# A change to a kernel

A Trainium2 kernel in raw Bass. Each change is traced through the code before it is run; then its result is given, and at the end why.

## The inputs

From the reference program:

~~~python
kernel_name = 'mk_adaln_d1_jaxref_r4_29dfa2'
~~~

The reference program's inputs, by name, type and shape:

~~~text
L0_attn_x: float32 [2, 2048, 256]
L0_attn_Wq: float32 [256, 1024]
L0_attn_bq: float32 [1024]
L0_attn_Wk: float32 [256, 1024]
L0_attn_bk: float32 [1024]
L0_attn_Wv: float32 [256, 1024]
L0_attn_bv: float32 [1024]
L0_attn_Wo: float32 [1024, 256]
L0_attn_bo: float32 [256]
L0_ffn_wqkv: float32 [2, 256, 1536]
L0_ffn_q_scale: float32 [2, 64]
L0_ffn_k_scale: float32 [2, 64]
L0_ffn_wo: float32 [2, 512, 256]
L0_ffn_ln_g: float32 [2, 256]
L0_ffn_ln_b: float32 [2, 256]
L0_ffn_w1: float32 [2, 256, 1364]
L0_ffn_b1: float32 [2, 1364]
L0_ffn_w2: float32 [2, 682, 256]
L0_ffn_b2: float32 [2, 256]
L0_c: float32 [2, 256]
L0_wmod: float32 [256, 1536]
~~~

## The kernel

This version passes the check below. Parts that the changes do not touch are left out, as marked.

~~~python
from contextlib import ExitStack
import numpy as np
import concourse.bass as bass
from concourse import mybir
F32 = mybir.dt.float32
F32R = mybir.dt.float32r
BF16 = mybir.dt.bfloat16
ALU = mybir.AluOpType
ACT = mybir.ActivationFunctionType
AX_X = mybir.AxisListType.X
P = 128
B, N, D = 2, 2048, 256
HALVES = D // P
T = 512
CHUNKS = N // T
EPS = 1e-5
HEADS, DH = 16, 64
# ... lines 18 to 41 left out
LAYERS, LHEADS, WIN = 2, 8, 128
INNER = LHEADS * DH
LPAIRS = LHEADS // 2
WINDOWS = N // WIN
ALL_WINDOWS = B * WINDOWS
ALL_CHUNKS = B * CHUNKS
ITEMS = 2
SLOTS = 4
WGROUPS = WINDOWS // SLOTS
SPLIT_AT = WINDOWS - SLOTS
MASKS = 3
# ... lines 53 to 82 left out
def adaln_block(nc, x, Wq, bq, Wk, bk, Wv, bv, Wo, bo, wqkv, q_scale, k_scale, wo, ln_g, ln_b, w1, b1, w2, b2,
            c_in, wmod, eye, rot, masks, out):
    ctx = ExitStack()
    with ctx, nc.allow_non_contiguous_dma(reason="small per-feature vectors, a feature a partition"):
        def sb(name, shape, dt=F32, at=ctx):
            return at.enter_context(nc.sbuf_tensor(name, shape, dt))
        def sem(name):
            return ctx.enter_context(nc.semaphore(name))
        xT = sb("xT", [P, B, HALVES, N])
        identf = sb("identf", [P, P])
        ones_ln = sb("ones_ln", [P, P])
        ones = sb("ones", [P, DH])
        mod = sb("mod", [P, 12, B])
# ... lines 96 to 101 left out
        epst = sb("epst", [P, 1])
# ... lines 103 to 112 left out
        wqkv_h = [sb(f"w{n}_h", [P, HALVES, T], F32R) for n in "qkv"]
# ... lines 114 to 127 left out
        wqk_h = [sb(f"wqk{s}", [P, HALVES, 3 * DH], at=att) for s in range(2)]
# ... lines 129 to 131 left out
        prob = [sb(f"prob{i}", [P, 2 * T], at=att) for i in range(PRING)]
        acc_p = [sb(f"accp{i}", [P, 2 * T], at=att) for i in range(CP)]
        acc_d = [sb(f"accd{i}", [P, 2 * T], at=att) for i in range(CP)]
        o_raw = [sb(f"o_raw{i}", [P, T], at=att) for i in range(CP)]
        oT = sb("oT", [P, N], at=att)
        mx4 = sb("mx4", [P, 2, KT // 2, CHUNKS], at=att)
# ... lines 138 to 154 left out
        att.close()
        ffn = ExitStack()
        xf = sb("xf", [P, HALVES, B * (N + 1)], at=ffn)
        raw = ExitStack()
        wqkv_l = sb("wqkv_l", [P, HALVES, 3 * INNER], at=raw)
        raw.close()
        wqkv_low = sb("wqkv_low", [P, HALVES, 3 * INNER], F32R, at=ffn)
        wo_l = sb("wo_l", [P, LPAIRS, D], at=ffn)
        raw = ExitStack()
        w1_l = sb("w1_l", [P, HALVES, 2 * HID], at=raw)
        w2_l = sb("w2_l", [P, HT, D], at=raw)
# ... lines 166 to 171 stand in the diff
        vec_b = sb("vec_b", [P, HALVES], at=ffn)
        vec_b1 = sb("vec_b1", [P, 2, HT], at=ffn)
        vec_b2 = sb("vec_b2", [P, HALVES], at=ffn)
        rot_l = sb("rot_l", [P, WINDOWS, 4, DH], at=ffn)
        scales = sb("scales", [P, 4, DH], at=ffn)
        mask_b = sb("mask_b", [P, MASKS, 2 * WIN], BF16, at=ffn)
        identb = sb("identb", [P, P], BF16, at=ffn)
        q_l = [sb(f"q_l{i}", [P, LPAIRS, WIN], at=ffn) for i in range(2)]
        both = ExitStack()
        hc_h = [sb(f"hc_h{i}", [P, HALVES, WIN], F32R, at=both) for i in range(2)]
        hc_l = [sb(f"hc_l{i}", [P, HALVES, WIN], F32R, at=both) for i in range(2)]
        qk_u = sb("qk_u", [P, 2 * INNER], at=both)
        qk_w = sb("qk_w", [P, 2 * INNER], at=both)
        ssq = sb("ssq", [P, 2 * LHEADS], at=both)
        ssc = sb("ssc", [P, 2 * LHEADS], at=both)
        rnorm = sb("rnorm", [P, 2 * LHEADS], at=both)
        k_l = sb("k_l", [P, LPAIRS, SLOTS, WIN], at=both)
# ... lines 189 to 194 stand in the diff
        oL = sb("oL", [P, LPAIRS, WIN], at=both)
        both.close()
        hn_h = [sb(f"hn_h{i}", [P, HALVES, T], F32R, at=ffn) for i in range(2)]
        hn_l = [sb(f"hn_l{i}", [P, HALVES, T], F32R, at=ffn) for i in range(2)]
        gl = [sb(f"gl{i}", [P, T], at=ffn) for i in range(2)]
        uf = [sb(f"uf{i}", [P, T], at=ffn) for i in range(2)]
        ug_h = [sb(f"ug_h{i}", [P, T], F32R, at=ffn) for i in range(3)]
        ug_l = [sb(f"ug_l{i}", [P, T], F32R, at=ffn) for i in range(3)]
        x_sum = sb("x_sum", [P, T], at=ffn)
        ffn.close()
        psum = ctx.enter_context(nc.psum_tensor("psum", [P, 8, T], F32))
        QK_B, V_B, OL_B, NORM_AT = 4, 6, 7, 2
        S_BANK, O_BANK, M_BANK = 0, 4, 5
        id_in, c_raw, wm_in, bo_in = sem("id_in"), sem("c_raw"), sem("wm_in"), sem("bo_in")
        x0_in, x1_in = [sem(f"x0_in{q}") for q in range(QUADS)], sem("x1_in")
        sum_ok, neg_ok, sq_ok, var_ok, rs_ok, h0_ok = (sem(n) for n in ("sum_ok", "neg_ok", "sq_ok", "var_ok", "rs_ok", "h0_ok"))
        neg1_ok, sq1_ok, var1_ok, rs1_ok, h1_ok = (sem(n) for n in ("neg1_ok", "sq1_ok", "var1_ok", "rs1_ok", "h1_ok"))
        ht_full, ht_dve, ht_act = sem("ht_full"), sem("ht_dve"), sem("ht_act")
        vv_full, vv_ok, bo_full, gabo_ok, xt_full, xt_ok = (sem(n) for n in ("vv_full", "vv_ok", "bo_full", "gabo_ok", "xt_full", "xt_ok"))
        pm_full, pm_free, pm_turn, pm_neg = sem("pm_full"), sem("pm_free"), sem("pm_turn"), sem("pm_neg")
        cst = sem("cst")
        su_a, su_p, su_d = sem("su_a"), sem("su_p"), sem("su_d")
        bar = sem("bar")
# ... lines 218 to 223 stand in the diff
        pj_full, pj_hi, pj_dup, pj_dve = sem("pj_full"), sem("pj_hi"), sem("pj_dup"), sem("pj_dve")
        kl_in = [sem(f"kl_in{s}") for s in range(2)]
        ring_full, ring_free = sem("ring_full"), sem("ring_free")
        s_full, exp_done, pv_done = sem("s_full"), sem("exp_done"), sem("pv_done")
        pool_sum, dve_sum = sem("pool_sum"), sem("dve_sum")
        o_free, oT_ready = sem("o_free"), sem("oT_ready")
        mx_red, mrow = sem("mx_red"), sem("mrow")
        rcp_ok = sem("rcp_ok")
        ot_full, ot_tok = sem("ot_full"), sem("ot_tok")
        stored = [sem(f"stored{i}") for i in range(4)]
        mask_f_view = lp[:, 0:MASKS, :]
        tok_out = [lpT[:, i].rearrange("p s n -> p (s n)") for i in range(4)]
        lw_in, l1_in, msk_in, msk_ok = sem("lw_in"), sem("l1_in"), sem("msk_in"), sem("msk_ok")
        rot_ok, zp_ok = sem("rot_ok"), sem("zp_ok")
        hc_ok, qk_full, vl_full, sq_done, ss_done, rn_done = (sem(n) for n in ("hc_ok", "qk_full", "vl_full", "sq_done", "ss_done", "rn_done"))
        ru_done, rot_done, qkT_full, qkT_read, vl_read, pc_done = (sem(n) for n in ("ru_done", "rot_done", "qkT_full", "qkT_read", "vl_read", "pc_done"))
        ls_full, lneg_done, lexp_done, lrcp_done, lp_done = (sem(n) for n in ("ls_full", "lneg_done", "lexp_done", "lrcp_done", "lp_done"))
        lpT_full, lpT_read, ol_full, ol_read, lo_full, lo_read = (sem(n) for n in ("lpT_full", "lpT_read", "ol_full", "ol_read", "lo_full", "lo_read"))
        ag_full, gelu_done, ug_done, y_read = (sem(n) for n in ("ag_full", "gelu_done", "ug_done", "y_read"))
        hc_hi, wa_hi, wa_lo = sem("hc_hi"), sem("wa_hi"), sem("wa_lo")
        w_hi, w_lo, hn_hi, ug_hi, ug_lo, down_done = (sem(n) for n in ("w_hi", "w_lo", "hn_hi", "ug_hi", "ug_lo", "down_done"))
        fin_ok = sem("fin_ok")
        block = ctx.enter_context(nc.Block())
        PH_ATT, PH_LN2, PH_L0 = 0, 1, 2
        PH_STORE = PH_L0 + 2 * LAYERS
# ... lines 249 to 259 left out
        def head_order(which, hh):
# ... lines 261 to 266 left out
            for g in range(GROUPS):
                upto = placed[g] if maxima else 0
                done = (placed[g - 1] if g else 0) if maxima else 0
# ... lines 270 to 293 left out
        def places(kind, j, hh):
# ... lines 295 to 314 left out
        def place(which, hh, kind):
# ... lines 316 to 337 left out
        LW_L = 16 * 10
# ... lines 339 to 343 left out
        def sum_mean(pe, n, done):
            pe.wait_ge(ln_c, n + 1)
            pe.wait_ge(x_summed, done)
            pe.matmul(psum[:, 0, :], ones_ln[:], x_sum[:], start=True, stop=True).then_inc(ln_mu, 1)
        def sum_variance(pe, n, par, done):
            pe.wait_ge(sq_summed, done)
            pe.wait_ge(ln_sd, n + 1)
            pe.matmul(psum[:, 1, :], ones_ln[:], lns[par][:, 0, :], start=True, stop=True).then_inc(ln_var, 1)
        def ln_mean(pe, n, src):
            pe.wait_ge(ln_c, n + 1)
            for h in range(HALVES):
                mm = pe.matmul(psum[:, 0, :], ones_ln[:], src(h), start=(h == 0), stop=(h == HALVES - 1))
            mm.then_inc(ln_mu, 1)
        def ln_variance(pe, n, par):
            pe.wait_ge(ln_sq, n + 1)
            pe.wait_ge(ln_sd, n + 1)
            for h in range(HALVES):
                mm = pe.matmul(psum[:, 1, :], ones_ln[:], lns[par][:, h, :], start=(h == 0), stop=(h == HALVES - 1))
            mm.then_inc(ln_var, 1)
        def ln_square(act, n, par):
            act.wait_ge(ln_c, n + 2)
            act.wait_ge(ln_var, n + 1)
            act.activation(lns[par][:], lnc[par][:], ACT.Square).then_inc(ln_sq, 1)
        def ln_deviation(act, n, par):
            act.wait_ge(ln_var, n + 3)
            act.wait_ge(ln_done, n + 1)
            act.activation(lnr[par][:], psum[:, 1, :], ACT.Sqrt, bias=epst[:, 0:1]).then_inc(ln_sd, 1)
        def ln_centre(dve, n, par, src):
            dve.wait_ge(ln_mu, n + 1)
            dve.wait_ge(ln_done, n + 1)
            for h in range(HALVES):
                op = dve.tensor_tensor(lnc[par][:, h, :], src(h), psum[:, 0, :], ALU.subtract)
            op.then_inc(ln_c, 1)
        def ln_inverse(dve, n, par):
            dve.wait_ge(ln_sd, n + 2)
            dve.wait_ge(ln_sq, n + 1)
            dve.reciprocal(lnr[par][:], lnr[par][:]).then_inc(ln_r, 1)
        def ln_gain(dve, n, par, gain):
            dve.wait_ge(ln_r, n * 3 + 1)
            for h in range(HALVES):
                dve.scalar_tensor_tensor(lnc[par][:, h, :], lnc[par][:, h, :], gain(h), lnr[par][:],
                                         ALU.mult, ALU.mult).then_inc(ln_r, 1)
            dve.wait_ge(ln_r, n * 3 + 3)
        def ln_scale(dve, n, par, dst, gain, shift):
            ln_inverse(dve, n, par)
            ln_gain(dve, n, par, gain)
            for h in range(HALVES):
                op = dve.tensor_scalar(dst(h), lnc[par][:, h, :], shift(h), None, ALU.add)
            op.then_inc(ln_done, 1)
        def xt(place):
            b, c = place
# ... lines 395 to 420 stand in the diff
        def window_at(b, i, r, ahead=0):
            if isinstance(i, int):
                return divmod(b * WINDOWS + i * SLOTS + r + ahead, WINDOWS)
            return b, i * SLOTS + r + ahead
        def windows_left(b, i, r):
            return ALL_WINDOWS - 1 - (b * WINDOWS + i * SLOTS + r) if isinstance(i, int) else SLOTS
        def opens_batch(b, i, r, ahead=0):
            return isinstance(i, int) and window_at(b, i, r, ahead)[1] == 0
        def windows(eng, prologue, body):
            prologue()
            for b in range(B):
                for r in range(SLOTS):
                    body(b, 0, r)
                with eng.Fori(1, WGROUPS - 1) as i:
                    for r in range(SLOTS):
                        body(b, i, r)
                for r in range(SLOTS):
# ... lines 438 to 447 left out
        def split_part(b, i, r):
            k = b * WINDOWS + i * SLOTS + r - SPLIT_AT if isinstance(i, int) else -1
            return k if 0 <= k < PARTS else None
        @block.sync
        def _(sp):
            sp.dma_start(identf[:], eye).then_inc(id_in, 16)
# ... lines 454 to 456 left out
            for q in range(QUADS):
                sp.dma_start(x_quads[0][q], x[0, q * T:(q + 1) * T, :].rearrange("(t p) d -> p t d", p=P)).then_inc(x0_in[q], 16)
            def load_head(hexpr, s):
                cols = slice(hexpr * DH, hexpr * DH + DH) if isinstance(hexpr, int) else bass.ds(hexpr * DH, DH)
                for i, w in enumerate((Wq, Wk, Wq)):
                    sp.dma_start(wqk_h[s][:, :, i * DH:(i + 1) * DH], w[:, cols].rearrange("(h p) n -> p h n", p=P)).then_inc(w_in[s], 16)
# ... lines 463 to 486 left out
            def pair(p, behind, hp, following, which):
# ... lines 488 to 498 left out
                if which != FIRST:
                    sp.wait_ge(ring_full, OFF_RING + rb + place(which, 0, "out") + 1)
# ... lines 501 to 511 left out
            for q in range(QUADS):
                sp.dma_start(x_quads[1][q], x[1, q * T:(q + 1) * T, :].rearrange("(t p) d -> p t d", p=P)).then_inc(x1_in, 16)
# ... lines 514 to 531 left out
            sp.dma_start(mask_f_view, masks).then_inc(msk_in, 16)
            def load_attention(l):
                at_l = slice(l, l + 1) if isinstance(l, int) else bass.ds(l, 1)
                sp.dma_start(rot_l[:], rot.rearrange("(w p) t d -> p w t d", p=P)).then_inc(lw_in, 16)
                for h in range(HALVES):
                    sp.dma_start(wqkv_l[:, h, :], wqkv[at_l, h * P:(h + 1) * P, :].rearrange("o p n -> (o p) n")).then_inc(lw_in, 16)
                sp.dma_start(wo_l[:], wo[at_l].rearrange("o (k p) n -> p (o k) n", p=P)).then_inc(lw_in, 16)
                for j, v in ((0, q_scale), (2, k_scale)):
                    row = v[at_l, :]
                    sp.dma_start(scales[:, j, :], row.broadcast_to([P, DH])).then_inc(lw_in, 16)
                    for o in range(2):
                        sp.dma_start(scales[:, j + 1, o * 32:(o + 1) * 32], row[:, (1 - o) * 32:(2 - o) * 32].broadcast_to([P, 32])).then_inc(lw_in, 16)
            def load_mlp(l):
# ... lines 545 to 555 left out
                for dst, src in ((vec_g, ln_g), (vec_b, ln_b), (vec_b2, b2)):
                    sp.dma_start(dst[:], src[at_l, :].rearrange("o (h p) -> p (o h)", p=P)).then_inc(l1_in, 16)
# ... lines 558 to 579 left out
        def _(pool):
# ... lines 581 to 589 left out
            for e in range(2):
                pool.memset(one[e * DH:e * DH + 1, :].bitcast(F32), 1.0).then_inc(cst, 1)
# ... lines 592 to 594 left out
            def inverse_deviation(b, q):
                at = slice(4 * q, 4 * q + 4)
                pool.tensor_tensor(st_rs[:, b, at], st_var[:, b, at], minus_half[:, 0:1].broadcast_to([P, 4]), ALU.pow).then_inc((rs_ok, rs1_ok)[b], 1)
# ... lines 598 to 600 left out
            for q in range(QUADS):
                at = slice(4 * q, 4 * q + 4)
                pool.wait_ge(sq1_ok, 4 * (q + 1))
                pool.tensor_scalar(st_var[:, 1, at], st_ssq[:, 1, at], 1.0 / D, EPS, ALU.mult, ALU.add).then_inc(var1_ok, 1)
# ... lines 605 to 607 left out
                for t in range(4):
                    i = 4 * q + t
                    op = pool.tensor_scalar(h_quads[1][q][:, t, :], x_quads[1][q][:, t, :], st_neg[:, 1, i:i + 1], st_rs[:, 1, i:i + 1], ALU.add, ALU.mult)
                op.then_inc(h1_ok, 1)
            def head_sums(G):
                for cp in range(CP):
                    for i, kt in enumerate(POOL_SEQ):
                        n = G * (CP * POOL_OPS) + OFF_POOL + cp * POOL_OPS + i
                        pool.wait_ge(pool_sum, n)
                        if kt == JOIN:
                            pool.wait_ge(dve_sum, G * (CP * DVE_OPS) + OFF_DVE + (cp + 1) * DVE_OPS)
                            pool.tensor_tensor(acc_p[cp][:], acc_p[cp][:], acc_d[cp][:], ALU.add).then_inc(pool_sum, 1)
                            continue
                        pool.wait_ge(exp_done, G * STEPS + cp * KT + kt + 1)
                        first = acc_p[cp] if i else prob[SUM_POOL[0] % PRING]
                        pool.tensor_tensor(acc_p[cp][:], first[:], prob[kt % PRING][:], ALU.add).then_inc(pool_sum, 1)
            with pool.Fori(0, ALL_PAIRS) as p:
# ... lines 625 to 630 stand in the diff
                def inverse_norm(n):
                    pool.wait_ge(ss_done, n * 2 + 2)
                    pool.tensor_tensor(rnorm[:], ssc[:], minus_half[:, 0:1].broadcast_to([P, 2 * LHEADS]), ALU.pow).then_inc(rn_done, 1)
                def scale_probs(n, it):
                    pool.wait_ge(lrcp_done, n * ITEMS + it + 1)
                    hs = slice(it * IH, (it + 1) * IH)
                    pool.tensor_tensor(lp[:, hs, :], lp[:, hs, :], lrcp[:, hs].unsqueeze(2).broadcast_to([P, IH, 2 * WIN]), ALU.mult).then_inc(lp_done, 1)
# ... lines 638 to 641 left out
                def split_low(k):
                    pool.wait_ge(w_hi, l * PARTS + k + 1)
                    pool.tensor_tensor(weight_part(k, w1_low, w2_low), weight_part(k, w1_l, w2_l), weight_part(k, w1_h, w2_h), ALU.subtract).then_inc(w_lo, 1)
                def pool_window(b, i, r):
                    n, left, part = n0 + b * WINDOWS + i * SLOTS + r, windows_left(b, i, r), split_part(b, i, r)
# ... lines 647 to 651 left out
                    if part is not None:
                        split_low(part)
                windows(pool, pool_prologue, pool_window)
                phase_end(pool, PH_L0 + l * 2)
                def gated_low(k, t, size):
                    pool.wait_ge(ug_hi, k + 1)
                    pool.wait_ge(ug_lo, k + 2)
                    pool.tensor_tensor(ug_l[t % 3][0:size, :], uf[t % 2][0:size, :], ug_h[t % 3][0:size, :], ALU.subtract).then_inc(ug_lo, 1)
                def shifted_sum(c):
                    pool.wait_ge(ln_mu, MLP_N[l] + c)
                    lo, hi = (xf[:, h, columns(c // CHUNKS, c % CHUNKS * T, T, shifted=h)] for h in range(HALVES))
                    pool.tensor_tensor(x_sum[:], lo, hi, ALU.add).then_inc(x_summed, 1)
                def square_sum(c):
                    pool.wait_ge(ln_sq, MLP_N[l] + c + 1)
# ... lines 666 to 668 left out
                for c in range(ALL_CHUNKS):
# ... lines 670 to 678 left out
        def _(act):
# ... lines 680 to 683 left out
            def centred_squares(b, q):
                for t in range(4):
# ... lines 686 to 688 left out
                    act.activation(squares[b][:, i % 2, :], x_quads[b][q][:, t, :], ACT.Square, bias=st_neg[:, b, i:i + 1], accum_out=st_ssq[:, b, i:i + 1]).then_inc((sq_ok, sq1_ok)[b], 1)
            def next_means(q):
                if q == 0:
                    act.wait_ge(x1_in, 16 * QUADS)
                for t in range(4):
# ... lines 694 to 696 left out
                    act.activation(copies[:, i % 2, :], x_quads[1][q][:, t, :], ACT.Copy, scale=-1.0 / D, accum_out=st_neg[:, 1, i:i + 1]).then_inc(neg1_ok, 1)
# ... lines 698 to 700 left out
            def project(G, s, bank=S_BANK):
                for i in range(QK_ITEMS):
# ... lines 703 to 707 left out
                    act.activation(kh[s][k, cols], ps[k], ACT.Identity, bias=bqk_h[s][k, e:e + 1]).then_inc(pj_hi, 1)
                    act.wait_ge(pj_hi, G * QK_ITEMS + i + 1)
                    act.activation(kh[s][q, cols], kh[s][k, cols], ACT.Copy).then_inc(pj_dup, 1)
# ... lines 711 to 720 left out
            for q in range(QUADS):
                act.wait_ge(ht_full, HALVES * q + 2)
                act.activation(hT[:, 1, q * T:(q + 1) * T], psum[:, HALVES * (q % 2) + 1, :], ACT.Identity, bias=mod[:, 1, 0:1], scale=mod[:, 3, 0:1]).then_inc(ht_act, 1)
            project(0, 0, 4)
            project(1, 1)
            for i in range(V_ITEMS):
                act.wait_ge(vv_full, i + 1)
                act.activation(vv[:, i * V_TILES:(i + 1) * V_TILES, :], psum[:, i, :].rearrange("p (t d) -> p t d", d=P), ACT.Copy).then_inc(vv_ok, 1)
# ... lines 729 to 736 left out
            def read_out(G, cp):
                act.wait_ge(pv_done, G * STEPS + OFF_S + (cp + 1) * KT)
                act.wait_ge(oT_ready, G * CP + cp + 1)
                act.activation(o_raw[cp][:], psum[:, O_BANK, :], ACT.Copy).then_inc(o_free, 1)
            def exps(G):
                for t in range(STEPS):
                    act.wait_ge(s_full, G * STEPS + t + 1)
                    act.wait_ge(pv_done, G * STEPS + OFF_S + t - PRING + 1)
                    cp, kt = divmod(t - PRING, KT)
# ... lines 746 to 753 left out
            for p in range(ALL_PAIRS - 1):
                act.activation(exp_of_eps[:], epst[:], ACT.Exp)
                for hh in range(2):
                    exps(head_index(p, hh))
                    project(head_index(p + 1, hh), hh)
                    read_out(head_index(p, hh), 1)
            for hh in range(2):
# ... lines 761 to 767 stand in the diff
                def window_high(at, par):
                    b, w = at
                    for h in range(HALVES):
                        op = act.activation(hc_h[par][:, h, :], xf[:, h, columns(b, w * WIN, WIN, shifted=h)], ACT.Copy)
                    op.then_inc(hc_hi, 1)
                def square(n):
                    act.wait_ge(qk_full, n + 1)
                    act.activation(qk_sq[:], psum[:, QK_B:QK_B + 2, :].rearrange("p a n -> p (a n)"), ACT.Square).then_inc(sq_done, 1)
                def read_turned(n, r):
                    act.wait_ge(qkT_full, n + 1)
                    qT = psum[:, QK_B, :].rearrange("p (m n) -> p m n", n=WIN)
                    act.activation(q_l[r % 2][:], qT, ACT.Copy)
                    act.activation(k_l[:, :, r % SLOTS, :], psum[:, QK_B + 1, :].rearrange("p (m n) -> p m n", n=WIN), ACT.Copy).then_inc(qkT_read, 1)
                def read_values(n, r):
                    act.wait_ge(vl_full, n + 1)
                    act.activation(v_l[r % SLOTS][:], psum[:, V_B, :], ACT.Copy).then_inc(vl_read, 1)
                def exp_item(n, it):
                    act.wait_ge(lneg_done, n * ITEMS + it + 1)
                    for h in range(IH):
                        hh = it * IH + h
                        op = act.activation(lp[:, hh, :], psum[:, 2 * it + h // 2, (h % 2) * 2 * WIN:(h % 2 + 1) * 2 * WIN], ACT.Exp,
                                            bias=lneg[:, hh:hh + 1], scale=1.0, accum_out=lsum[:, hh:hh + 1])
                    op.then_inc(lexp_done, 1)
                def read_probs(n, it):
                    act.wait_ge(lpT_full, n * ITEMS + it + 1)
                    act.activation(lpT[:, it * IH:(it + 1) * IH].rearrange("p h s n -> p (h s n)"),
                                   psum[:, 2 * it:2 * it + 2, :].rearrange("p a n -> p (a n)"), ACT.Copy).then_inc(lpT_read, 1)
                def split_high(k):
                    if k == 0:
                        act.wait_ge(l1_in, (l + 1) * MLP_IN)
# ... lines 798 to 806 stand in the diff
                    read_turned(n0, 0)
                    act.wait_ge(vl_full, n0 + 1)
                    window_high((0, 2), 0)
                    square(n0 + 1)
                    read_values(n0 + 1, 1)
                    read_turned(n0 + 1, 1)
                    act.wait_ge(vl_full, n0 + 2)
                    window_high((0, 3), 1)
# ... lines 815 to 817 left out
                def act_window(b, i, r):
                    n, left, part = n0 + b * WINDOWS + i * SLOTS + r, windows_left(b, i, r), split_part(b, i, r)
# ... lines 820 to 832 left out
                    act.activation(oL[:].rearrange("p m n -> p (m n)"), psum[:, OL_B, :], ACT.Copy).then_inc(ol_read, 1)
                    if left >= 3:
                        read_values(n + 3, r + 3)
                    if part is not None:
                        split_high(part)
                windows(act, act_prologue, act_window)
                phase_end(act, PH_L0 + l * 2)
                m0, q0 = l * ALL_CHUNKS, MLP_N[l]
                def act_norm(c, par):
                    ln_square(act, q0 + c, par)
                    ln_deviation(act, q0 + c, par)
                def act_chunk(c):
                    par, has_next = c % 2, c + 1 < ALL_CHUNKS
                    for t, (o, size) in enumerate(HID_TILES):
# ... lines 847 to 850 left out
                        act.activation(gl[t % 2][0:size, :], psum[rows, gate_bank(t), :], ACT.Gelu, bias=vec_b1[rows, 1, t:t + 1]).then_inc(gelu_done, 1)
# ... lines 852 to 857 left out
                        act.activation(ug_h[t % 3][0:size, :], uf[t % 2][0:size, :], ACT.Copy).then_inc(ug_hi, 1)
# ... lines 859 to 864 left out
        def _(dve):
# ... lines 866 to 868 left out
            def means(q):
# ... lines 870 to 873 left out
                dve.tensor_scalar(st_neg[:, 0, at], st_sum[:, at], -1.0 / D, None, ALU.mult).then_inc(neg_ok, 1)
            def variances(q):
                at = slice(4 * q, 4 * q + 4)
                dve.wait_ge(sq_ok, 4 * (q + 1))
                dve.tensor_scalar(st_var[:, 0, at], st_ssq[:, 0, at], 1.0 / D, EPS, ALU.mult, ALU.add).then_inc(var_ok, 1)
# ... lines 879 to 895 left out
            dve.tensor_copy(mod[:], psum[:, 0, 0:12 * B].rearrange("p (j b) -> p j b", b=B)).then_inc(su_d, 1)
            dve.wait_ge(su_d, 1)
            for j0 in (2, 8):
                dve.tensor_scalar(mod[:, j0:j0 + 2, :], mod[:, j0:j0 + 2, :], 1.0, None, ALU.add).then_inc(su_d, 1)
            dve.wait_ge(su_d, 3)
            for q in range(QUADS):
                dve.wait_ge(ht_full, HALVES * q + 1)
                dve.tensor_scalar(hT[:, 0, q * T:(q + 1) * T], psum[:, HALVES * (q % 2), :], mod[:, 2, 0:1], mod[:, 0, 0:1], ALU.mult, ALU.add).then_inc(ht_dve, 1)
            gview = mod[:].rearrange("p (g k) b -> p g k b", g=2)[:, :, 4:6, :]
            dve.tensor_scalar(gsign[:], gview, 0.0, 2.0, ALU.is_ge, ALU.mult).then_inc(su_d, 1)
            dve.scalar_tensor_tensor(gsize[:], gview, -1.0, gview, ALU.mult, ALU.max).then_inc(su_d, 1)
# ... lines 907 to 909 left out
            dve.scalar_tensor_tensor(gview, gsign[:], -1.0, gsize[:], ALU.add, ALU.mult).then_inc(su_d, 1)
            dve.wait_ge(su_d, 7)
            def proj_qk(G, s, i, bank=S_BANK):
# ... lines 913 to 917 left out
                dve.scalar_tensor_tensor(kl[s][k, cols], ps[k], bqk_h[s][k, e:e + 1], kh[s][k, cols], ALU.add, ALU.subtract).then_inc(pj_dve, 1)
            def out_bias():
# ... lines 920 to 922 left out
                for b in range(B):
                    dve.tensor_tensor(gabo[:, b, :], mod[:, 4:6, b:b + 1].rearrange("p k o -> p (k o)"), bo_all[:], ALU.mult).then_inc(gabo_ok, 1)
# ... lines 925 to 939 left out
            dve.tensor_scalar(nmx[:], psum[0:KT, 4, 0:P], -1.0, None, ALU.mult).then_inc(pm_neg, 1)
# ... lines 941 to 954 left out
            def max_neg(G, rb, r, count):
                ps = ring_wait(rb, r)
                dve.wait_ge(mrow, G * 32 + 32)
                dve.tensor_scalar(nmx[:], ps[0:KT, 0:P], -1.0, None, ALU.mult).then_inc(ring_free, count)
            def next_hidden(rb, r, i, count):
# ... lines 960 to 962 left out
                op.then_inc(ring_free, count)
# ... lines 964 to 971 left out
            def normalise(G, rb, i, hh, cp):
                ps = ring_wait(rb, i)
                dve.reciprocal(ps, ps).then_inc(rcp_ok, 1)
# ... lines 975 to 983 left out
            def out_tile(b, rb, i, j):
                ps = ring_wait(rb, i)
                c, m = divmod(j, HALVES)
                xs = xT[:, b, m, c * T:(c + 1) * T]
                dve.scalar_tensor_tensor(xs, ps, mod[:, 4 + m, b:b + 1], xs, ALU.mult, ALU.add).then_inc(ring_free, 1)
            def pair(p, behind, b, which):
                rb = ring_base(p, behind)
                for hh in range(2):
                    G, s = head_index(p, hh), hh
                    for kind, j, r in PLAN[which][hh]:
# ... lines 994 to 999 left out
                        elif kind == "turn_h":
                            next_hidden(rb, r, j, places(kind, j, hh))
                        elif kind == "values":
                            cp, kt = divmod(j, KT)
# ... lines 1004 to 1011 left out
                        elif kind == "out":
                            out_tile(b, rb, r, j)
            pair(0, False, 0, FIRST)
            for p in range(1, PAIRS - 1):
                pair(p, False, 0, MIDDLE)
            pair(PAIRS - 1, False, 0, BRIDGE)
            pair(PAIRS, True, 0, MIDDLE)
            for p in range(PAIRS + 1, ALL_PAIRS - 1):
# ... lines 1020 to 1033 stand in the diff
                def window_low(n, at, par):
                    b, w = at
                    dve.wait_ge(hc_hi, n + 1)
                    for h in range(HALVES):
                        op = dve.tensor_tensor(hc_l[par][:, h, :], xf[:, h, columns(b, w * WIN, WIN, shifted=h)], hc_h[par][:, h, :], ALU.subtract)
                    op.then_inc(hc_ok, 1)
                def rotate_start(n, w):
                    dve.wait_ge(sq_done, n + 1)
                    dve.tensor_reduce(ssq[:], qk_sq[:].rearrange("p (h d) -> p h d", d=DH), AX_X, ALU.add).then_inc(ss_done, 1)
                    dve.wait_ge(ss_done, n * 2 + 1)
                    dve.tensor_scalar(ssc[:], ssq[:], 1e-24, None, ALU.max).then_inc(ss_done, 1)
                    at = bass.ds(w, 1) if not isinstance(w, int) else slice(w, w + 1)
                    qk = psum[:, QK_B:QK_B + 2, :].rearrange("p a (h d) -> p a h d", d=DH)
                    u = qk_u[:].rearrange("p (a h d) -> p a h d", a=2, d=DH)
                    v = qk_w[:].rearrange("p (a h d) -> p a h d", a=2, d=DH)
                    tab = rot_l[:, at].rearrange("p o (a t) d -> p (o a) t d", a=2)
                    for a in range(2):
                        dve.tensor_tensor(u[:, a], qk[:, a], tab[:, a, 0:1, :].broadcast_to([P, LHEADS, DH]), ALU.mult)
                        for o in range(2):
                            dst, src = slice(o * 32, (o + 1) * 32), slice((1 - o) * 32, (2 - o) * 32)
                            op = dve.tensor_tensor(v[:, a, :, dst], qk[:, a, :, src],
                                                   tab[:, a, 1:2, dst].broadcast_to([P, LHEADS, 32]), ALU.mult)
# ... lines 1056 to 1059 left out
                def rotate_norm(n):
                    dve.wait_ge(ru_done, n * 2 + 2)
                    dve.wait_ge(rn_done, n + 1)
                    dve.tensor_tensor(qk_w[:].rearrange("p (h d) -> p h d", d=DH), qk_u[:].rearrange("p (h d) -> p h d", d=DH),
                                      rnorm[:].unsqueeze(2).broadcast_to([P, 2 * LHEADS, DH]), ALU.mult).then_inc(rot_done, 1)
                def item_max(n, it):
                    hs = slice(it * IH, (it + 1) * IH)
                    dve.wait_ge(ls_full, n * ITEMS + it + 1)
                    dve.tensor_reduce(lneg[:, hs], psum[:, 2 * it:2 * it + 2, :].rearrange("p a (h k) -> p (a h) k", k=2 * WIN), AX_X, ALU.max,
                                      negate=True).then_inc(lneg_done, 1)
                def item_rcp(n, it):
                    hs = slice(it * IH, (it + 1) * IH)
                    dve.wait_ge(lexp_done, n * ITEMS + it + 1)
# ... lines 1073 to 1088 stand in the diff
                    rotate_norm(n0)
                    window_low(n0 + 2, (0, 2), 0)
                    rotate_start(n0 + 1, 1)
                    rotate_add(n0 + 1)
                    rotate_norm(n0 + 1)
                    window_low(n0 + 3, (0, 3), 1)
                    rotate_start(n0 + 2, 2)
                    rotate_add(n0 + 2)
                    item_max(n0, 0)
                    item_rcp(n0, 0)
                def residual(n, at):
                    b, w = at
                    dve.wait_ge(lo_full, n + 1)
                    cols = columns(b, w * WIN, WIN)
                    dve.tensor_tensor(xf[:, :, cols], xf[:, :, cols], psum[:, OL_B, 0:HALVES * WIN].rearrange("p (h n) -> p h n", n=WIN), ALU.add).then_inc(lo_read, 1)
                def dve_window(b, i, r):
                    n, left = n0 + b * WINDOWS + i * SLOTS + r, windows_left(b, i, r)
# ... lines 1106 to 1124 left out
                m0, q0 = l * ALL_CHUNKS, MLP_N[l]
                dve.wait_ge(l1_in, (l + 1) * MLP_IN)
                def gain(h):
                    return vec_g[:, h:h + 1]
                def shift(h):
                    return vec_b[:, h:h + 1]
# ... lines 1131 to 1145 left out
                def dve_chunk(c):
                    par, has_next, m = c % 2, c + 1 < ALL_CHUNKS, m0 + c
                    for t, (o, size) in enumerate(HID_TILES):
# ... lines 1149 to 1153 left out
                        dve.scalar_tensor_tensor(uf[t % 2][0:size, :], psum[0:size, 2 + t % 2, :], vec_b1[0:size, 0, t:t + 1], gl[t % 2][0:size, :],
                                                 ALU.add, ALU.mult).then_inc(ug_done, 1)
# ... lines 1156 to 1180 left out
        def _(pe):
# ... lines 1182 to 1243 left out
            def turn(G, rb, r, count):
                ps = ring_slot(rb, r)
                pe.wait_ge(mx_red, G + 1)
                pe.transpose(ps[0:KT, 0:P], mx1[:], identf[:]).then_inc(ring_full, count)
            def turn_next(rb, r, i, count):
# ... lines 1249 to 1251 left out
                turn_twin(M_BANK + r % RING, twin(h_quads[1], i)).then_inc(ring_full, count)
# ... lines 1253 to 1284 left out
            def out_tile(G, rb, r, j, use):
# ... lines 1286 to 1290 left out
                pe.matmul(ps, wo_p[:, m * P:(m + 1) * P], oT[:, c * T:(c + 1) * T], start=True, stop=True).then_inc(ring_full, 1)
            def pair(p, behind, which):
                rb = ring_base(p, behind)
                for hh in range(2):
# ... lines 1295 to 1298 left out
                    for kind, j, r in PLAN[which][hh]:
# ... lines 1300 to 1313 left out
                        elif kind == "proj_qk":
                            if j % 2 == 0:
                                pe.wait_ge(exp_done, G * STEPS + STEPS - 1 + j // 2)
                            if j == 0 and which == BRIDGE and hh == 0:
                                pe.wait_ge(ring_free, OFF_RING + RING + rb + place(BRIDGE, 0, "turn_h") + 2)
# ... lines 1319 to 1344 left out
            def turn_input(k):
                b, i = divmod(k, TWINS)
# ... lines 1347 to 1374 left out
            pe.transpose(psum[0:KT, 4, 0:P], mx1[:], identf[:]).then_inc(pm_turn, 1)
            pe.wait_ge(cst, 6)
            pe.wait_ge(gabo_ok, B)
            pe.wait_ge(xt_ok, 2 * TWINS)
            pe.sem_inc(bar_left, 1)
            pair(0, False, FIRST)
            for p in range(1, PAIRS - 1):
                pair(p, False, MIDDLE)
            pair(PAIRS - 1, False, BRIDGE)
            for p in range(PAIRS, ALL_PAIRS - 1):
# ... lines 1385 to 1391 stand in the diff
                pe.wait_ge(lw_in, (l + 1) * LW_L)
                pe.wait_ge(msk_ok, 2)
                def project(dst, par, a):
                    for h in range(HALVES):
                        high, low = wqkv_h[a][:, h, :], wqkv_low[:, h, a * INNER:(a + 1) * INNER]
                        for i, (x_part, w_part) in enumerate(((hc_h, high), (hc_h, low), (hc_l, high))):
                            mm = pe.matmul(dst, x_part[par][:, h, :], w_part, start=(h == 0 and i == 0), stop=(h == HALVES - 1 and i == 2))
                    return mm
# ... lines 1400 to 1409 left out
                def turn_qk(n):
                    pe.wait_ge(rot_done, n + 1)
                    for a in range(2):
                        for p in range(LPAIRS):
                            mm = pe.transpose(psum[:, QK_B + a, p * WIN:(p + 1) * WIN], qk_w[:, a * INNER + p * P:a * INNER + (p + 1) * P], identf[:])
                    mm.then_inc(qkT_full, 1)
                def local_scores(n, r, it, first=False):
# ... lines 1417 to 1419 left out
                    r = r % SLOTS
                    slots = slice(0, SLOTS, SLOTS - 1) if r == 0 else slice(r - 1, r + 1)
                    m = 0 if first else 1 if r == 0 else 2
                    mask = mask_b[:, m:m + 1, :]
                    for o in range(2):
                        pe.matmul(psum[:, 2 * it + o, :].rearrange("p (t k) -> p t k", t=2), identb[:], mask.broadcast_to([P, 2, 2 * WIN]),
                                  start=True, stop=False, skip_group_check=True)
                    for a in range(2):
                        for o in range(2):
                            rows = slice(o * DH, (o + 1) * DH)
# ... lines 1430 to 1460 left out
                def pe_prologue():
                    pe.wait_ge(wa_lo, (l + 1) * 3)
# ... lines 1463 to 1468 left out
                    pe.wait_ge(zp_ok, l + 1)
# ... lines 1470 to 1571 left out
~~~

## The check

Each version is built for the chip and then run in the instruction-level simulator with its race detector on. The run must end, and the outputs must be finite and agree with the reference within bounds. A version can fail by a data race, a semaphore race, a deadlock, NaN or inf, wrong values, a read of memory that it has not written, or a refusal by the build. The simulator fills memory that was never written with NaN and refuses most reads of bytes that still belong to an earlier tile.

## Change 1, to the kernel above

~~~diff
--- before.py
+++ after.py
@@ -166,6 +166,10 @@
         raw.close()
         w1_low = sb("w1_low", [P, HALVES, 2 * HID], F32R, at=ffn)
         w2_low = sb("w2_low", [P, HT, D], F32R, at=ffn)
+        raw = ExitStack()
+        mid = [sb(f"mid{i}", [P, HALVES, T], at=raw) for i in range(3)]
+        mid_sq = [sb("mid_sq", [P, HALVES, T], at=raw)]
+        raw.close()
         w1_h = sb("w1_h", [P, HALVES, 2 * HID], F32R, at=ffn)
         w2_h = sb("w2_h", [P, HT, D], F32R, at=ffn)
         vec_g = sb("vec_g", [P, HALVES], at=ffn)
@@ -189,6 +193,9 @@
         v_l = [sb(f"v_l{i}", [P, INNER], at=both) for i in range(SLOTS)]
         lp = sb("lp", [P, LHEADS, 2 * WIN], at=both)
         lpT = sb("lpT", [P, LHEADS, 2, WIN], at=both)
+        mid_sq.append(lpT[:].rearrange("p h s n -> p (h s n)")[:, 0:HALVES * T].rearrange("p (h n) -> p h n", h=HALVES))
+        mid_dev = sb("mid_dev", [P, ALL_CHUNKS, T // P], at=both)
+        mid_inv = sb("mid_inv", [P, ALL_CHUNKS, T // P], at=both)
         lneg = sb("lneg", [P, LHEADS], at=both)
         lsum = sb("lsum", [P, LHEADS], at=both)
         lrcp = sb("lrcp", [P, LHEADS], at=both)
@@ -218,6 +225,8 @@
         bar_left = sem("bar_left")
         ln_mu, ln_c, ln_sq, ln_var, ln_sd, ln_done = (sem("ln_" + s) for s in ("mu", "c", "sq", "var", "sd", "done"))
         ln_r = sem("ln_r")
+        mid_mu, mid_c, mid_sqd, mid_var, mid_sd, mid_rs, mid_row, mid_gain, mid_done = (
+            sem("mid_" + n) for n in ("mu", "c", "sqd", "var", "sd", "rs", "row", "gain", "done"))
         x_summed, sq_summed = sem("x_summed"), sem("sq_summed")
         w_in = [sem(f"w_in{s}") for s in range(2)]
         wo_in, wv_in = sem("wo_in"), sem("wv_in")
@@ -395,26 +404,10 @@
             return lambda h: xT[:, b, h, c * T:(c + 1) * T]
         def batch_chunks(b):
             return [(b, c) for c in range(CHUNKS)]
-        LN2_N = 0
-        MLP_N = [LN2_N + ALL_CHUNKS * (1 + l) for l in range(LAYERS)]
-        def ln_pe(pe, n0, places):
-            ln_mean(pe, n0, xt(places[0]))
-            for c in range(len(places)):
-                if c + 1 < len(places):
-                    ln_mean(pe, n0 + c + 1, xt(places[c + 1]))
-                ln_variance(pe, n0 + c, c % 2)
-        def ln_act(act, n0, count):
-            ln_square(act, n0, 0)
-            for c in range(count):
-                if c + 1 < count:
-                    ln_square(act, n0 + c + 1, (c + 1) % 2)
-                ln_deviation(act, n0 + c, c % 2)
-        def ln_dve(dve, n0, places, dst, gain, shift):
-            ln_centre(dve, n0, 0, xt(places[0]))
-            for c, place in enumerate(places):
-                if c + 1 < len(places):
-                    ln_centre(dve, n0 + c + 1, (c + 1) % 2, xt(places[c + 1]))
-                ln_scale(dve, n0 + c, c % 2, dst(place), gain(place), shift(place))
+        MLP_N = [ALL_CHUNKS * l for l in range(LAYERS)]
+        MEAN_B, VAR_B, ROW_B = (0, 4), (1, 5), (2, 6)
+        def mid_x(c):
+            return xt(divmod(c, CHUNKS))
         def columns(b, t0, size, shifted=0):
             start = b * (N + 1) + t0 + (1 - shifted)
             return slice(start, start + size) if isinstance(start, int) else bass.ds(start, size)
@@ -625,6 +618,20 @@
                 for hh in range(2):
                     head_sums(head_index(p, hh))
             phase_end(pool, PH_ATT)
+            pool.wait_ge(msk_in, 16)
+            pool.tensor_copy(mask_b[:], mask_f_view).then_inc(msk_ok, 1)
+            pool.tensor_copy(identb[:], identf[:]).then_inc(msk_ok, 1)
+            for z in (xf[:, :, 0:1], xf[:, :, N + 1:N + 2]):
+                pool.memset(z, 0.0)
+            pool.memset(k_l[:, :, SLOTS - 1, :], 0.0)
+            pool.memset(v_l[SLOTS - 1][:], 0.0).then_inc(zp_ok, 1)
+            for a in range(3):
+                pool.wait_ge(wa_hi, a + 1)
+                part = slice(a * INNER, (a + 1) * INNER)
+                pool.tensor_tensor(wqkv_low[:, :, part], wqkv_l[:, :, part], wqkv_h[a][:], ALU.subtract).then_inc(wa_lo, 1)
+            pool.wait_ge(lw_in, LW_L)
+            pool.tensor_tensor(rot_l[:].rearrange("p w t d -> p w (t d)"), rot_l[:].rearrange("p w t d -> p w (t d)"),
+                               scales[:].rearrange("p t d -> p (t d)").unsqueeze(1).broadcast_to([P, WINDOWS, 4 * DH]), ALU.mult).then_inc(rot_ok, 1)
             phase_end(pool, PH_LN2)
             for l in range(LAYERS):
                 n0 = l * ALL_WINDOWS
@@ -761,7 +768,33 @@
                 exps(head_index(ALL_PAIRS - 1, hh))
                 read_out(head_index(ALL_PAIRS - 1, hh), 1)
             phase_end(act, PH_ATT)
-            ln_act(act, LN2_N, ALL_CHUNKS)
+            def mid_square(c):
+                act.wait_ge(mid_c, c + 1)
+                if c >= 2:
+                    act.wait_ge(mid_var, c - 1)
+                act.activation(mid_sq[c % 2][:], mid[c % 3][:], ACT.Square).then_inc(mid_sqd, 1)
+            def mid_deviation(c):
+                act.wait_ge(mid_var, c + 1)
+                act.activation(mid_dev[:, c, :], psum[:, VAR_B[c % 2], 0:T // P], ACT.Sqrt, bias=epst[:, 0:1]).then_inc(mid_sd, 1)
+            def mid_shift(c):
+                act.wait_ge(mid_gain, c + 1)
+                b, at = divmod(c, CHUNKS)
+                for h in range(HALVES):
+                    y = xf[:, h, columns(b, at * T, T)]
+                    op = act.activation(y, y, ACT.Identity, bias=mod[:, 6 + h, b:b + 1])
+                op.then_inc(mid_done, 1)
+            mid_square(0)
+            for c in range(ALL_CHUNKS):
+                mid_deviation(c)
+                if c + 1 < ALL_CHUNKS:
+                    mid_square(c + 1)
+                if c >= 1:
+                    mid_shift(c - 1)
+                if c == 4:
+                    act.wait_ge(lw_in, LW_L)
+                    for a in range(3):
+                        act.activation(wqkv_h[a][:], wqkv_l[:, :, a * INNER:(a + 1) * INNER], ACT.Copy).then_inc(wa_hi, 1)
+            mid_shift(ALL_CHUNKS - 1)
             phase_end(act, PH_LN2)
             for l in range(LAYERS):
                 n0 = l * ALL_WINDOWS
@@ -798,9 +831,10 @@
                     act.activation(weight_part(k, w1_h, w2_h), weight_part(k, w1_l, w2_l), ACT.Copy).then_inc(w_hi, 1)
                 def act_prologue():
                     window_high((0, 0), 0)
-                    act.wait_ge(lw_in, (l + 1) * LW_L)
-                    for a in range(3):
-                        act.activation(wqkv_h[a][:], wqkv_l[:, :, a * INNER:(a + 1) * INNER], ACT.Copy).then_inc(wa_hi, 1)
+                    if l > 0:
+                        act.wait_ge(lw_in, (l + 1) * LW_L)
+                        for a in range(3):
+                            act.activation(wqkv_h[a][:], wqkv_l[:, :, a * INNER:(a + 1) * INNER], ACT.Copy).then_inc(wa_hi, 1)
                     window_high((0, 1), 1)
                     square(n0)
                     read_values(n0, 0)
@@ -1020,14 +1054,31 @@
                 pair(p, True, 1, MIDDLE)
             pair(ALL_PAIRS - 1, True, 1, LAST)
             phase_end(dve, PH_ATT)
-            ln_dve(dve, LN2_N, batch_chunks(0) + batch_chunks(1), lambda at: lambda h: xf[:, h, columns(at[0], at[1] * T, T)],
-                   lambda at: lambda h: mod[:, 8 + h, at[0]:at[0] + 1], lambda at: lambda h: mod[:, 6 + h, at[0]:at[0] + 1])
-            dve.wait_ge(msk_in, 16)
-            dve.tensor_copy(mask_b[:], mask_f_view).then_inc(msk_ok, 1)
-            dve.wait_ge(msk_ok, 1)
-            for z in (xf[:, :, 0:1], xf[:, :, N + 1:N + 2]):
-                dve.memset(z, 0.0)
-            dve.tensor_copy(identb[:], identf[:]).then_inc(msk_ok, 1)
+            def mid_centre(c):
+                dve.wait_ge(mid_mu, c + 1)
+                if c >= 3:
+                    dve.wait_ge(mid_gain, c - 2)
+                for h in range(HALVES):
+                    op = dve.tensor_tensor(mid[c % 3][:, h, :], mid_x(c)(h), psum[:, MEAN_B[c % 2], :], ALU.subtract)
+                op.then_inc(mid_c, 1)
+            def mid_inverse(c):
+                dve.wait_ge(mid_sd, c + 1)
+                dve.reciprocal(mid_inv[:, c, :], mid_dev[:, c, :]).then_inc(mid_rs, 1)
+            def mid_scale(c):
+                b, at = divmod(c, CHUNKS)
+                dve.wait_ge(mid_row, c + 1)
+                dve.wait_ge(mid_c, c + 1)
+                for h in range(HALVES):
+                    op = dve.scalar_tensor_tensor(xf[:, h, columns(b, at * T, T)], mid[c % 3][:, h, :], mod[:, 8 + h, b:b + 1],
+                                                  psum[:, ROW_B[c % 2], :], ALU.mult, ALU.mult)
+                op.then_inc(mid_gain, 1)
+            mid_centre(0)
+            mid_centre(1)
+            for c in range(ALL_CHUNKS):
+                mid_inverse(c)
+                if c + 2 < ALL_CHUNKS:
+                    mid_centre(c + 2)
+                mid_scale(c)
             phase_end(dve, PH_LN2)
             for l in range(LAYERS):
                 n0 = l * ALL_WINDOWS
@@ -1073,16 +1124,18 @@
                     dve.reciprocal(lrcp[:, hs], lsum[:, hs]).then_inc(lrcp_done, 1)
                 def dve_prologue():
                     window_low(n0, (0, 0), 0)
-                    for a in range(3):
-                        dve.wait_ge(wa_hi, l * 3 + a + 1)
-                        part = slice(a * INNER, (a + 1) * INNER)
-                        dve.tensor_tensor(wqkv_low[:, :, part], wqkv_l[:, :, part], wqkv_h[a][:], ALU.subtract).then_inc(wa_lo, 1)
+                    if l > 0:
+                        for a in range(3):
+                            dve.wait_ge(wa_hi, l * 3 + a + 1)
+                            part = slice(a * INNER, (a + 1) * INNER)
+                            dve.tensor_tensor(wqkv_low[:, :, part], wqkv_l[:, :, part], wqkv_h[a][:], ALU.subtract).then_inc(wa_lo, 1)
                     window_low(n0 + 1, (0, 1), 1)
-                    dve.memset(k_l[:, :, SLOTS - 1, :], 0.0)
-                    dve.memset(v_l[SLOTS - 1][:], 0.0).then_inc(zp_ok, 1)
-                    dve.wait_ge(lw_in, (l + 1) * LW_L)
-                    dve.tensor_tensor(rot_l[:].rearrange("p w t d -> p w (t d)"), rot_l[:].rearrange("p w t d -> p w (t d)"),
-                                      scales[:].rearrange("p t d -> p (t d)").unsqueeze(1).broadcast_to([P, WINDOWS, 4 * DH]), ALU.mult).then_inc(rot_ok, 1)
+                    if l > 0:
+                        dve.memset(k_l[:, :, SLOTS - 1, :], 0.0)
+                        dve.memset(v_l[SLOTS - 1][:], 0.0).then_inc(zp_ok, 1)
+                        dve.wait_ge(lw_in, (l + 1) * LW_L)
+                        dve.tensor_tensor(rot_l[:].rearrange("p w t d -> p w (t d)"), rot_l[:].rearrange("p w t d -> p w (t d)"),
+                                          scales[:].rearrange("p t d -> p (t d)").unsqueeze(1).broadcast_to([P, WINDOWS, 4 * DH]), ALU.mult).then_inc(rot_ok, 1)
                     dve.wait_ge(rot_ok, l + 1)
                     rotate_start(n0, 0)
                     rotate_add(n0)
@@ -1385,7 +1438,38 @@
                 pair(p, True, MIDDLE)
             pair(ALL_PAIRS - 1, True, LAST)
             phase_end(pe, PH_ATT)
-            ln_pe(pe, LN2_N, batch_chunks(0) + batch_chunks(1))
+            def mid_mean(c):
+                if c >= 2:
+                    pe.wait_ge(mid_c, c - 1)
+                for h in range(HALVES):
+                    mm = pe.matmul(psum[:, MEAN_B[c % 2], :], ones_ln[:], mid_x(c)(h), start=(h == 0), stop=(h == HALVES - 1))
+                mm.then_inc(mid_mu, 1)
+            def mid_variance(c):
+                pe.wait_ge(mid_sqd, c + 1)
+                if c >= 2:
+                    pe.wait_ge(mid_sd, c - 1)
+                for t in range(T // P):
+                    for h in range(HALVES):
+                        mm = pe.matmul(psum[:, VAR_B[c % 2], t:t + 1], mid_sq[c % 2][:, h, t * P:(t + 1) * P], ones_ln[:, 0:1],
+                                       start=(h == 0), stop=(h == HALVES - 1))
+                mm.then_inc(mid_var, 1)
+            def mid_rows(c):
+                pe.wait_ge(mid_rs, c + 1)
+                if c >= 2:
+                    pe.wait_ge(mid_gain, c - 1)
+                for t in range(T // P):
+                    mm = pe.matmul(psum[:, ROW_B[c % 2], t * P:(t + 1) * P], mid_inv[:, c, t:t + 1].broadcast_to([P, P]), identf[:],
+                                   start=True, stop=True)
+                mm.then_inc(mid_row, 1)
+            mid_mean(0)
+            mid_mean(1)
+            mid_variance(0)
+            for c in range(ALL_CHUNKS):
+                if c + 2 < ALL_CHUNKS:
+                    mid_mean(c + 2)
+                mid_rows(c)
+                if c + 1 < ALL_CHUNKS:
+                    mid_variance(c + 1)
             phase_end(pe, PH_LN2)
             for l in range(LAYERS):
                 n0 = l * ALL_WINDOWS
~~~

### Trace

1. The hunks in order.
- Line 166: `mid0..2` and `mid_sq` ([P,2,512] fp32, 4 KiB per partition each) in a closed `raw` scope just before `w1_h`, `w2_h`.
- Line 189: `mid_sq[1]` is a view of `lpT`; new `mid_dev`, `mid_inv`, [P,8,4].
- Line 218: nine `mid_*` semaphores.
- Line 395: `LN2_N`, `ln_pe`, `ln_act`, `ln_dve` removed; `MLP_N` becomes [0, 8]; banks MEAN (0,4), VAR (1,5), ROW (2,6).
- Pool: takes over `mask_b`, `identb`, the `xf` pad memsets, and layer 0's `k_l`/`v_l` zeroing, `wqkv_low` and `rot_l` scaling.
- Act: `mid_square`, `mid_deviation`, `mid_shift`, layer 0's `wqkv_h` copies at c == 4.
- Act prologue: split only for l > 0.
- DVE: `mid_centre`, `mid_inverse`, `mid_scale`.
- DVE prologue: moved work only for l > 0.
- PE: `mid_mean`, `mid_variance`, `mid_rows`.

2. Does the `ln_*` chain still count? The waits depend on n alone: `ln_mean` waits `ln_c >= n + 1`, and `ln_centre` adds one per n. At n = 0 the old code therefore needed a preset of 1; the preset lines are left out. The old middle norm used n = 0..7 and the MLP began at 8. Now the MLP begins at n = 0 with those same presets. `shifted_sum(1)` waits `ln_mu >= 1`, and layer 1 starts at 8 after eight increments. The renumbering is consistent.

3. Can the new pipeline stall? First trips, in dependency order:
- PE `mid_mean(0)`, `mid_mean(1)`: mid_mu = 2. DVE `mid_centre(0)`, `(1)`: mid_c = 2.
- Act `mid_square(0)` needs mid_c 1: mid_sqd = 1. PE `mid_variance(0)`: mid_var = 1. Act `mid_deviation(0)`: mid_sd = 1. DVE `mid_inverse(0)`: mid_rs = 1.
- PE `mid_mean(2)` needs mid_c 1; `mid_rows(0)` needs mid_rs 1: mid_row = 1. DVE `mid_centre(2)` needs mid_mu 3, then `mid_scale(0)`: mid_gain = 1.
- Act `mid_square(1)` needs mid_c 2; PE `mid_variance(1)`: mid_var = 2. Act `mid_deviation(1)`, `mid_square(2)` (mid_c 3, mid_var 1), `mid_shift(0)` (mid_gain 1).
Trip c = 4: PE `mid_mean(6)` needs mid_c 5 (centre 4, DVE trip 2); `mid_rows(4)` needs mid_rs 5 and mid_gain 3; `mid_variance(5)` needs mid_sqd 6, whose square needs mid_c 6 (centre 5, DVE trip 3, mean 5 from PE trip 3). Last: `mid_rows(7)` needs mid_rs 8 and mid_gain 6; `mid_shift(7)` needs mid_gain 8. Every wait points to an earlier trip or an earlier line, so no cycle forms.

4. PSUM banks. Mean bank c % 2: `mid_mean(c)` waits `mid_c >= c - 1`, that is centre c − 2, the last reader. Variance bank: `mid_variance(c)` waits `mid_sd >= c - 1`, deviation c − 2. Row bank: `mid_rows(c)` waits `mid_gain >= c - 1`, scale c − 2. Each reader waits for the producer's increment, which sits on the last matmul; the Trainium skill, "TensorE: Matmul & The Clock Gate", states that matmuls complete in program order. Banks 0/4 and 2/6 are read only by DVE, 1/5 only by Act, so two readers never share a bank.

5. Accumulation bits in `mid_variance`. For t = 0: h = 0 with start, h = 1 with stop, on column 0; then t = 1 starts on column 1. The Trainium skill, "PSUM — Partial Sum Buffer", states that a start clears the bits of the bank, not the data. Group t is finished before group t + 1 starts, so columns 0..3 keep their sums. `mid_rows` never accumulates.

6. The arithmetic. The stationary operand `mid_sq[:, h, t*128:(t+1)*128]` is [features, tokens] and the moving one is `ones_ln[:, 0:1]`, so partition m of column t holds the variance of token t·128 + m, with the scale the old variance matmul used. In `mid_rows`, lhsT[k, m] = inv[k] and the moving operand is `identf`, so out[m, n] = inv[n]: each row holds the inverse deviation along tokens. `mid_scale` gives centred · gain · inverse, `mid_shift` adds `mod[:, 6 + h, b]`. Gain and shift indices equal the removed ones.

7. SBUF rings. `mid[c % 3]` is rewritten by centre c after `mid_gain >= c - 2` (scale c − 3). Is Act's square c − 3 also done? Scale c − 3 waited on rows, which waited on inverse, deviation, variance and `mid_sqd >= c - 2`; the chain covers it. `mid_sq[c % 2]` is rewritten after `mid_var >= c - 1`. `mid_dev` and `mid_inv` have one slice per chunk. `xf`: `mid_shift(c)` follows `mid_gain >= c + 1`; chunk columns for b = 0 are 1..2048 and for b = 1 2050..4097, while pool zeroes columns 0 and 2049. These are disjoint.

8. Is `mid_sq[1]` clear of the mask? `mask_f_view` lies in `lp`, the view lies in `lpT` (first 1024 of 2048 elements). `lp` is allocated before `lpT` and the two do not overlap, so pool's mask copy and Act's odd squares touch different bytes.

9. Aliases and space. The four scratch tiles take 16 KiB where `w1_h` begins; `HID` is left out, so whether they end inside `w1_h`/`w2_h` cannot be summed. `w1_h` is written by `split_high` near window 12, after `phase_end(act, PH_LN2)`. `mid_dev` and `mid_inv` add 256 bytes in `both` and are written under their own names before each read. The load `load_attention(0)` writes `wqkv_l`, `wo_l`, `rot_l`, `scales`, all outside the scratch range as allocated.

10. Pool's moved work. `mask_b` follows `msk_in >= 16`; `msk_ok` reaches 2 and PE waits for 2. The old wait for 1 is gone, and the wait for 2 needs both copies. `zp_ok` sits on the second memset only; PE's read of `k_l` slot 3 also lies behind `phase_end(..., PH_LN2)`, whose body is left out. The subtract waits `wa_hi >= a + 1`, raised by Act after `lw_in >= 160`. It writes `wqkv_low` over `wqkv_l` bytes in place after Act has read that part. Pool already writes F32R through `split_low`, with SBUF operands only. Counts for layer 1: wa_hi 4..6, wa_lo 6, zp_ok 2, rot_ok 2, matching the waits. Does `lw_in` arrive before the end of PH_LN2? Act waits for it inside that phase; where SP calls `load_attention(0)` is left out.

11. New operand forms. One-column fp32 matmul outputs start 4-byte aligned. `mid_scale` and `mid_centre` take one PSUM input each. The stationary operand of `mid_rows` has a free step of 0; the passing code broadcasts only a moving operand, and the Trainium skill does not say whether this form is refused, so it stays open.

12. Weighing. No printed line shows a race, a cycle or a wrong formula. Open points: the step-0 stationary operand, the place of `load_attention(0)`, and the reach of the scratch alias. The riskiest new access is the rewrite of `mid[c % 3]` against Act's square, closed by `dve.wait_ge(mid_gain, c - 2)` through the chain of step 7. The forecast is a pass, with a build refusal as the next most likely outcome.

Verdict before the run: it passes the check (chance of passing: 66 in 100).

### Result

The version passed the check. It also gave the right result on a Trainium2 chip.

## Why change 1 passed

A near version failed with a data race:

~~~text
RaceCondition: Single-core race (core 0)
WRITE(mid0) without proper synchronization with prior op READ(mid0) which is DVE instruction #2974, but this WRITE is only synchronized with DVE instructions through #2971.
Prior Instruction I-15611 : DVE TensorScalarPtr wait:S[mid_c]>=1 out=[dt.float32@xf_set+1:[[8196, 128], [1, 512]]] in=[dt.float32@mid0_set:[[1024, 128], [1, 512]], dt.float32@mod_set+16:[[24, 128], [1, 1]], dt.float32@psum_set+1024:[[4096, 128], [1, 512]]] op0=AluOpType.mult reverse0=False op1=AluOpType.mult reverse1=False apply_transpose=False is_tensor_scalar_addr=False is_scalar_tensor_tensor=True is_tensor_tensor_scan=False negate_second_output=False 
[cut]
~~~

From that version to this one:

~~~diff
--- before.py
+++ after.py
@@ -1057,4 +1057,6 @@
             def mid_centre(c):
                 dve.wait_ge(mid_mu, c + 1)
+                if c >= 3:
+                    dve.wait_ge(mid_gain, c - 2)
                 for h in range(HALVES):
                     op = dve.tensor_tensor(mid[c % 3][:, h, :], mid_x(c)(h), psum[:, MEAN_B[c % 2], :], ALU.subtract)
~~~

The tightest place is the three-slot ring `mid[c % 3]`, which VectorE both writes and reads. VectorE issues centre 0, centre 1, inverse 0, centre 2, scale 0, inverse 1, centre 3. Centre 3 rewrites `mid0` shortly after `mid_scale(0)` read it.

The message's prior instruction, I-15611, is that read. It has `wait:S[mid_c]>=1`, output `xf_set+1`, scalar `mod_set+16` (`mod[:, 8, 0]`) and `psum_set+1024` (bank 2, `ROW_B[0]`). The write's line is cut from the message, but only `mid_centre` writes `mid0`, and its first write after this read is `mid_centre(3)`. In the near version that centre waits only for `mid_mu >= 4`. That count comes from `mid_mean(3)`, which TensorE issues before `mid_rows(2)`, its first wait on `mid_gain`, so nothing on that path has waited on `mid_gain`. The write is therefore ordered only through #2971, short of #2974.

The rule comes from the message: on VectorE, a write over bytes that an earlier instruction of the same engine reads needs a wait from which that read's completion follows, or an explicit drain between them, and queue order does not count. `dve.wait_ge(mid_gain, c - 2)` supplies it. At c = 3 it needs 1, which `mid_scale(0)` raises.

The Trainium skill, "VectorE: DVE Perf Modes", measures the same-engine hazard for read-after-write only. Whether the near version's write-after-read corrupts data on a chip is not run. The version with the wait was right there.

The trace in hindsight. Step 7 decided it: it tied the rewrite of `mid[c % 3]` to `mid_gain >= c - 2`, scale c − 3. Step 12 named the right line but paired it with "Act's square". That reader is covered without the line: before centre 3, `mid_inverse(1)` waits `mid_sd >= 2`, which lies behind `mid_var >= 2` and `mid_sqd >= 2`. The reader that needs the line is VectorE's own `mid_scale`.

Steps 2 (presets), 9 (`HID`, so also "outside the scratch range") and 10 (`phase_end`, the place of `load_attention(0)`) rested on left-out lines. The result settles these for this run, and the step-0 stationary operand of step 11 built and gave right values on the chip.

To carry over. When a change adds a ring of SBUF tiles in raw Bass that one engine both fills and reads, list every reader of a slot, the writer's own engine included. Check that the rewrite waits on a semaphore from which each reader's completion follows, directly or through a chain of waits, or, for a reader on the writer's own engine, that an explicit drain stands between them.
